# A change to a kernel

A Trainium2 kernel in raw Bass. Each change is traced through the code before it is run; then its result is given, and at the end why.

## The inputs

The reference program's inputs, by name, type and shape:

~~~text
x: float32 [8, 256, 128]
ctx_1024: float32 [8, 1601, 128]
mask_BxS2_bf0: bool [8, 1601]
g_xattn: float32 [1]
g_ffn: float32 [1]
L0_xattn_Wq: float32 [128, 1024]
L0_xattn_bq: float32 [1024]
L0_xattn_Wk: float32 [128, 1024]
L0_xattn_bk: float32 [1024]
L0_xattn_Wv: float32 [128, 1024]
L0_xattn_bv: float32 [1024]
L0_xattn_Wo: float32 [1024, 128]
L0_xattn_bo: float32 [128]
L0_ffn_W1: float32 [8, 128, 512]
L0_ffn_b1: float32 [8, 512]
L0_ffn_W2: float32 [8, 512, 128]
L0_ffn_b2: float32 [8, 128]
L0_ffn_Wr: float32 [128, 8]
L0_ffn_br: float32 [8]
~~~

## The kernel

This version passes the check below. Parts that the changes do not touch are left out, as marked.

~~~python
import concourse.bass as bass
from concourse import mybir
from contextlib import ExitStack
fp32 = mybir.dt.float32
bf16 = mybir.dt.bfloat16
i32 = mybir.dt.int32
u8 = mybir.dt.uint8
ALU = mybir.AluOpType
ACT = mybir.ActivationFunctionType
AX = mybir.AxisListType
P = 128
B, S, D = 8, 256, 128
SK = 1601
H, DK = 16, 64
# ... lines 15 to 17 left out
PAIRS = H // 2
FC = F // P
W3 = 3 * P
AHEAD = 3
SUMS = 2
SLOTS = 8
TSLOTS = 8
SHARED = B * PAIRS - 5
SCALE = DK ** -0.5
MASKED = -1e30 / SCALE
FLOOR = 5e29
# ... lines 29 to 39 left out
EARLY = ((B - 1) * S - E * (P - 1) + P - 1) // P
TURNS = (MT - EARLY) // RING
# ... lines 42 to 47 stand in the diff
    def up(self, instruction):
        instruction.then_inc(self.sem, 1)
        self.n += 1
    def wait(self):
        self.engine.wait_ge(self.sem, self.base + self.n)
# ... lines 53 to 57 left out
def settle(engine):
    engine.nop(nofuse=True)
def wait(engine, sem, value):
    if not isinstance(value, int) or value > 0:
        engine.wait_ge(sem, value)
def flamingo_layer(nc, x, ctx_in, mask, g_attn, g_ffn, wq, bq, wk, bk, wv, bv, wo, bo, w1, b1, w2, b2, wr, br, out):
    ctx = ExitStack()
    with ctx:
        def sb(name, shape, dt=fp32):
            return ctx.enter_context(nc.sbuf_tensor(name, shape, dt))
        def pb(name):
            return ctx.enter_context(nc.psum_tensor(name, [P, 512], fp32))
        def sem(name):
            return ctx.enter_context(nc.semaphore(name))
# ... lines 72 to 77 left out
        x_norm = sb("x_norm", [P, QT, D])
        ctx_now = sb("ctx_now", [P, QT, D])
        in_T = sb("in_T", [P, 2 * S])
        xT, cT = in_T[:, 0:S], in_T[:, S:2 * S]
        q_T = sb("q_T", [P, PAIRS, S])
# ... lines 83 to 89 stand in the diff
        row_sum = sb("row_sum", [P, SLOTS, QT])
        row_fix = sb("row_fix", [P, SLOTS, QT])
        row_inv = sb("row_inv", [P, SLOTS, QT])
        causal = sb("causal", [P, W3])
        mask_now = sb("mask_now", [P, W3])
# ... lines 95 to 112 left out
        NB = 3 * PAIRS + E * FC
        bias_rows = sb("bias_rows", [NB, P])
        bias_T = sb("bias_T", [P, NB])
# ... lines 116 to 125 left out
        ident = sb("ident", [P, P])
        before = sb("before", [P, P], bf16)
# ... lines 128 to 188 left out
        ps_s = [pb("ps_s0"), pb("ps_s1")]
        ps_t = [pb("ps_t0"), pb("ps_t1")]
        ps_o = pb("ps_o")
# ... lines 192 to 197 stand in the diff
        ps_wvo, ps_blind = ps_w[:, 0:D], ps_w[:, S:S + QT * B]
        ps_mean, ps_y = ps_w[:, 0:P], ps_w[:, P:P + D]
        kv_banks, q_banks = [ps_t[0], ps_t[1], ps_o], [ps_q, ps_kv, ps_w]
        ps_x = ps_s
        ps_h = ps_t
        ps_out = [ps_o, ps_kv]
# ... lines 204 to 216 left out
        xnorm_ready, ctxnow_ready = sem("xnorm_ready"), sem("ctxnow_ready")
        inT_done, inT_ready = sem("inT_done"), sem("inT_ready")
# ... lines 219 to 225 stand in the diff
        inv_ready, prob_ready = sem("inv_ready"), sem("prob_ready")
        probT_done, probT_kept, probT_act = sem("probT_done"), sem("probT_kept"), sem("probT_act")
        pv_done, oT_kept = sem("pv_done"), sem("oT_kept")
        wo_done, x2_ready = sem("wo_done"), sem("x2_ready")
# ... lines 230 to 236 left out
        wvT_done, wvT_kept, wvo_done, wvo_kept = sem("wvT_done"), sem("wvT_kept"), sem("wvo_done"), sem("wvo_kept")
        blind_ready, blind_kept = sem("blind_ready"), sem("blind_kept")
# ... lines 239 to 322 left out
        def _(pool):
# ... lines 324 to 347 left out
            g.tensor_scalar(e_less[:, :], iota_i[:, 0:E], -1000.0, None, ALU.add).then_inc(const_ready, 1)
# ... lines 349 to 367 left out
            def normalise(p, h, slot):
                if h == 0:
                    pool.wait_ge(inv_ready, p + 1)
                    settle(pool)
                for t, (lo, hi) in enumerate(((0, P), (P, W3))):
                    g.tensor_scalar(prob[:, slot, lo:hi], prob[:, slot, lo:hi], row_inv[:, slot, t:t + 1], 1.0,
                                    ALU.mult, ALU.mult).then_inc(prob_ready, 1)
            def sum_context(b):
                pool.wait_ge(ld_ctx, 32 * b + 32)
                g.tensor_tensor(ctx_buf[:, 0:6, :], ctx_buf[:, 0:6, :], ctx_buf[:, 6:12, :], ALU.add
                                ).then_inc(half_summed, 1)
                pool.wait_ge(half_summed, b + 1)
                g.tensor_tensor(ctx_buf[:, 9:12, :], ctx_buf[:, 0:3, :], ctx_buf[:, 3:6, :], ALU.add
                                ).then_inc(csum_ready, 1)
            def residual_of(b):
                wait(pool, x2_ready, 2 * b)
                pool.wait_ge(ld_x[1], 16)
                pool.wait_ge(y_kept, b + 1)
                g.tensor_tensor(residual[:, :, :], x_nat[:, bass.ds(b * QT, QT), :],
                                tg_bo[:, None, :].to_broadcast([P, QT, D]), ALU.add).then_inc(base_ready, 1)
                g.tensor_tensor(blind_y[:, :, :], tg_mean[:, None, :].to_broadcast([P, QT, D]),
                                blind_col[:, bass.ds(b, 1), :].rearrange("p o t -> p (o t)")[:, :, None].to_broadcast(
                                    [P, QT, D]), ALU.mult).then_inc(blindy_ready, 1)
                pool.wait_ge(base_ready, b + 1)
                pool.wait_ge(blindy_ready, b + 1)
                g.tensor_tensor(residual[:, :, :], residual[:, :, :], blind_y[:, :, :], ALU.add
                                ).then_inc(residual_ready, 1)
            def scatter(b, tiles=range(QT)):
                pool.wait_ge(slots_ready, b + 1)
                settle(pool)
                for t in tiles:
                    g.indirect_dma_start(out=sorted_rows[:, :],
                                         out_offset=bass.IndirectOffsetOnAxis(ap=slot_i[:, t:t + 1], axis=0),
                                         in_=rows[:, t, :], in_offset=None).then_inc(scattered, 16)
            def batch(b, first=False, last=False):
                for j in range(PAIRS):
# ... lines 404 to 425 stand in the diff
            pool.wait_ge(tg_ready, 1)
# ... lines 427 to 433 stand in the diff
                pool.wait_ge(out_ready, tile + 1)
                settle(pool)
# ... lines 436 to 453 left out
        def _(act):
            s = nc.scalar
            def context_now(b):
                act.wait_ge(ld_c[1], 16 * (B - 1))
                wait(act, inT_done, b)
                s.activation(ctx_now[:, :, :], ctx_nat[:, bass.ds(b * QT, QT), :], ACT.Copy
# ... lines 460 to 466 stand in the diff
                             bias=bias_T[:, j:j + 1]).then_inc(q_act, 1)
            def keep_kv(p, j, bank=ps_kv):
                act.wait_ge(kv_done, p - 1)
                s.activation(k_T[:, j, :], bank[:, 0:S], ACT.Identity,
                             bias=bias_T[:, PAIRS + j:PAIRS + j + 1]).then_inc(k_kept, 1)
                s.activation(v_nat[:, :, j * P:(j + 1) * P],
                             bank[:, S:2 * S].rearrange("p (t n) -> p t n", t=QT), ACT.Copy).then_inc(v_kept, 1)
            def keep_oT(b, p, j, done):
                act.wait_ge(pv_done, done)
# ... lines 476 to 489 stand in the diff
                s.activation(prob_T[:, slot % TSLOTS, :], ps_t[slot % 2][:, 0:W3], ACT.Copy).then_inc(probT_act, 1)
            def keep_wvT(half):
                act.wait_ge(wvT_done, half + 1)
                s.activation(wv_T[:, half * (PAIRS // 2):(half + 1) * (PAIRS // 2), :],
                             ps_w[:, :].rearrange("p (c n) -> p c n", n=P), ACT.Copy).then_inc(wvT_kept, 1)
            def keep_wvo():
                act.wait_ge(wvo_done, 1)
                s.activation(wvo[:, :], ps_wvo, ACT.Copy).then_inc(wvo_kept, 1)
                s.activation(blind_col[:, :, :], ps_blind.rearrange("p (t b) -> p b t", t=QT), ACT.Copy
                             ).then_inc(blind_kept, 1)
            def keep_mean(b):
                act.wait_ge(mean_done, b + 1)
                s.activation(ctx_mean[:, :], ps_mean, ACT.Copy).then_inc(mean_kept, 1)
            def keep_y(b):
                act.wait_ge(y_done, b + 1)
                wait(act, residual_ready, b)
                s.activation(tg_mean[:, :], ps_y, ACT.Identity, scale=tg[:, 0:1]).then_inc(y_kept, 1)
            def keep_x2T(b):
                act.wait_ge(x2T_done, b + 1)
# ... lines 509 to 537 stand in the diff
                    elif j % 2 == 1:
                        for i in (j - 1, j):
                            keep_oT(b, 8 * b + i, i, 8 * b + j + 1)
# ... lines 541 to 550 left out
                        for tile in range(2):
                            early_w1(tile)
# ... lines 553 to 560 stand in the diff
                expert = expert_of(tile)
                act.wait_ge(residual_ready, B)
                s.activation(w1_now[:, tile, :], packs[:, bass.ds(expert, 1), 0:W2_AT], ACT.Copy
                             ).then_inc(w1_early, 1)
            for i, b_ in enumerate((bq, bk, bv)):
# ... lines 566 to 569 left out
            s.activation(cT, ps_s[0][:, 0:S], ACT.Copy).then_inc(first_cT_ready, 1)
            act.wait_ge(biasT_done, 1)
            s.activation(bias_T[:, :], ps_w[:, 0:NB], ACT.Copy).then_inc(biasT_ready, 1)
            act.wait_ge(biasT_ready, 1)
            def first_k(j):
                act.wait_ge(k01_done, j + 1)
                s.activation(k_T[:, j, :], kv_banks[j][:, 0:S], ACT.Identity,
                             bias=bias_T[:, PAIRS + j:PAIRS + j + 1]).then_inc(k_kept, 1)
            def first_v(j):
                act.wait_ge(v01_done, 1)
                s.activation(v_nat[:, :, j * P:(j + 1) * P],
                             ps_o[:, j * S:(j + 1) * S].rearrange("p (t n) -> p t n", t=QT), ACT.Copy
                             ).then_inc(v_kept, 1)
            def last_q(j):
                act.wait_ge(q_done, j + 1)
# ... lines 585 to 591 left out
            s.activation(xT, ps_s[1][:, 0:S], ACT.Copy).then_inc(inT_ready, 1)
# ... lines 593 to 599 left out
            for j in range(4, PAIRS):
                keep_kv(j, j, kv_banks[(j - 2) % 3])
            exponentials(2)
            for j in range(PAIRS - 2, PAIRS):
                last_q(j)
            act.wait_ge(ld_small, 16 * 5)
# ... lines 606 to 612 stand in the diff
                s.activation(tile_T[:, r % 2, :], ps_x[r % 2][:, 0:P], ACT.Copy).then_inc(tileT_kept, 1)
            def keep_hidden(tile, r):
# ... lines 615 to 635 left out
        def _(dve):
# ... lines 637 to 673 left out
            def batch_scales(b, step):
                lo, hi = b * QT, (b + 1) * QT
# ... lines 676 to 680 left out
            def normalise_x(b):
                wait(dve, inT_done, b)
                for t in range(QT):
                    i = b * QT + t
                    v.tensor_scalar(x_norm[:, t, :], x_nat[:, bass.ds(i, 1), :], mv[:, bass.ds(i, 1), 0],
                                    rstd[:, bass.ds(i, 1)], ALU.subtract, ALU.mult).then_inc(xnorm_ready, 1)
            def mask_of(b):
                for lo, hi, keys in ((0, P, P), (P, W3, S)):
# ... lines 689 to 703 stand in the diff
                                     ALU.max))
            def invert_sums(p, slot):
                wait(dve, prob_ready, 4 * (p + 1) - 2 * SLOTS)
                n.wait()
                v.reciprocal(row_inv[:, slot:slot + 2, :], row_fix[:, slot:slot + 2, :]).then_inc(inv_ready, 1)
            def keep_probT(p, h, slot):
                head = 2 * p + h
# ... lines 711 to 716 stand in the diff
                    dve.wait_ge(wo_done, b + 1)
                    dve.wait_ge(residual_ready, b + 1)
                    wait(dve, scattered, 16 * QT * b)
                    for t in range(QT):
                        v.scalar_tensor_tensor(out=rows[:, t, 0:D], in0=bank[:, t * D:(t + 1) * D],
                                               scalar=tg[:, 0:1], in1=residual[:, t, :], op0=ALU.mult, op1=ALU.add
                                               ).then_inc(x2_ready, 1)
                    n.up(v.tensor_copy(rows[:, :, 2 * D].bitcast(i32), token_ids[:, bass.ds(b * QT, QT)]))
                elif step == 1:
                    dve.wait_ge(x2_ready, 2 * (b + 1))
# ... lines 727 to 743 left out
            def choose(b, step):
# ... lines 745 to 761 left out
                elif step == 5:
                    n.wait()
                    mine = pick[:, :, None].to_broadcast([P, QT, E])
                    v.tensor_tensor(choice_b[:, :, :], number, mine, ALU.is_equal).then_inc(choice_ready, 1)
                    n.up(v.tensor_tensor(choice[:, :, :], number, mine, ALU.is_equal))
            def place(b, step):
# ... lines 768 to 781 left out
            def sum_context(b):
                dve.wait_ge(csum_ready, b + 1)
                wait(dve, mean_done, b)
                v.reduce_sum(ctx_sum[:, :], ctx_buf[:, 9:13, :].rearrange("p j d -> p d j"), AX.X
                             ).then_inc(ctx_sum_ready, 1)
# ... lines 787 to 870 left out
            def early_w2(tile):
                if tile == 0:
                    dve.wait_ge(early_table_ready, 1)
                    dve.wait_ge(ld_ffn, 16 * (E + 2))
                    dve.wait_ge(q_done, 8 * B)
# ... lines 876 to 878 left out
            def between(b, j, at, first, last):
                here = 6 * j + at
                if first:
# ... lines 882 to 886 left out
                    if 30 <= here < 41:
                        norm_scales(2 * QT, NT, here - 30)
                    if 24 <= here < 26:
                        bias_columns(here - 24)
                    if here == 19:
                        sum_context(0)
# ... lines 893 to 908 stand in the diff
                for step in LAST_NORM.get(here, ()):
                    second_norm(b - 1, step)
                for step in LAST_CHOOSE.get(here, ()):
                    choose(b - 1, step)
                for step in LAST_PLACE.get(here, ()):
                    place(b - 1, step)
                for step in LAST_TABLE.get(here, ()):
                    early_table(step)
                if here == EMPTY_AT:
                    dve.wait_ge(empty_done, 1)
                    v.tensor_tensor(empty[0:E, :], ps_c[0], b2_s[:, :], ALU.add).then_inc(empty_kept, 1)
                    for q in range(1, P // QUAD):
                        v.tensor_copy(empty[q * QUAD:q * QUAD + E, :], ps_c[q]).then_inc(empty_kept, 1)
                if here == REST_AT:
                    dve.wait_ge(rest_done, 1)
                    v.tensor_tensor(rest[:, :], ps_rest, b2_s[:, :], ALU.add).then_inc(rest_ready, 1)
                if here in EARLY_W2:
                    early_w2(EARLY_W2.index(here))
# ... lines 927 to 935 stand in the diff
                    for h in range(2):
                        if ahead:
                            maximum(p + AHEAD, h, (2 * (j + AHEAD) + h) % SLOTS)
                        between(b, j, h, first, last)
# ... lines 940 to 948 stand in the diff
                        dve.wait_ge(max_ready, 4 * 8 * (b + 1))
                        mask_of(b + 1)
                    if first:
                        if j == 2:
                            n.up(v.tensor_copy(mask_f[:, :], mask_rows[:, :]))
# ... lines 954 to 959 stand in the diff
            for step in range(8):
                batch_scales(0, step)
            n.wait()
            normalise_x(0)
# ... lines 964 to 967 left out
            def first_q(j):
                dve.wait_ge(q_done, j + 1)
# ... lines 970 to 1005 left out
            batch(0, first=True)
            dve.wait_ge(ld_small, 16 * 5)
# ... lines 1008 to 1014 stand in the diff
                if part == 0:
# ... lines 1016 to 1026 left out
            def finish(tile, r):
                dve.wait_ge(y2_done, tile + 1)
                dve.wait_ge(based, tile + 1)
                v.scalar_tensor_tensor(out=tile_out[:, r, :], in0=ps_out[r % 2][:, 0:D], scalar=tg[:, 1:2],
                                       in1=tile_in[:, r, 0:D], op0=ALU.mult, op1=ALU.add).then_inc(out_ready, 1)
# ... lines 1032 to 1039 left out
            v.tensor_copy(x2_T[:, :], ps_w[:, S:2 * S]).then_inc(x2T_kept, 1)
# ... lines 1041 to 1072 left out
        def _(pe):
            t_ = nc.tensor
            def mm(out_, lhsT, rhs, start=True, stop=True, loose=False):
                return t_.matmul(out_, lhsT, rhs, start=start, stop=stop, skip_group_check=loose)
# ... lines 1077 to 1096 stand in the diff
                    all_q_kept(b - 1)
                else:
                    q_kept(b, j - 1)
                mm(ps_q[:, 0:S], wq_s[:, j * P:(j + 1) * P], xT).then_inc(q_done, 1)
            def keys_and_values(j, bank):
                mm(bank[:, 0:S], wk_s[:, j * P:(j + 1) * P], cT)
# ... lines 1103 to 1106 left out
            def project_kv(b, j):
                p = 8 * b + j
                pe.wait_ge(k_kept, p)
                pe.wait_ge(v_kept, p)
                keys_and_values(j, ps_kv)
            def first_k(j):
                mm(kv_banks[j][:, 0:S], wk_s[:, j * P:(j + 1) * P], cT).then_inc(k01_done, 1)
# ... lines 1114 to 1119 left out
            def first_kv(j):
                if j < 4:
                    pe.wait_ge(k_kept, j - 1)
                elif j == 4:
                    pe.wait_ge(v_kept, 2)
                    pe.wait_ge(ld_wk[1], 16)
                    pe.wait_ge(ld_wv[1], 16)
                else:
                    pe.wait_ge(k_kept, j - 2)
                    pe.wait_ge(v_kept, j - 2)
                keys_and_values(j, kv_banks[(j - 2) % 3])
            def first_q(j):
# ... lines 1132 to 1134 left out
                mm(q_banks[j % 3][:, 0:S], wq_s[:, j * P:(j + 1) * P], xT).then_inc(q_done, 1)
            def scores(p, j, b):
                pe.wait_ge(k_kept, p + 1)
# ... lines 1138 to 1143 left out
                wait(pe, max_ready, 4 * p)
                for t in range(QT):
                    for h in range(2):
                        mine = slice(h * DK, (h + 1) * DK)
# ... lines 1148 to 1153 stand in the diff
                if not isinstance(p, int) or p <= SHARED:
                    wait(pe, probT_kept, head - 1)
                elif h == 0:
                    pe.wait_ge(probT_kept, SHARED + p)
                else:
                    pe.wait_ge(probT_act, p - SHARED)
# ... lines 1160 to 1162 left out
                last.then_inc(probT_done, 1)
            def values(p, j, kept):
                if not isinstance(p, int) or p < SHARED:
                    pe.wait_ge(probT_kept, 2 * p + 2)
                else:
                    pe.wait_ge(probT_kept, SHARED + p + 1)
                    pe.wait_ge(probT_act, p - SHARED + 1)
                pe.wait_ge(v_kept, p + 1)
                wait(pe, oT_kept, kept)
                lo = j % 2 * S
                for t in range(QT):
                    for h in range(2):
                        slot = (2 * j + h) % TSLOTS
# ... lines 1176 to 1179 left out
            def output_projection(b):
                wait(pe, slots_ready, b)
                pe.wait_ge(y_kept, b + 1)
                for c in range(PAIRS):
                    if c >= PAIRS - 2:
                        pe.wait_ge(oT_kept, 8 * b + c + 1)
                    for t in range(QT):
                        last = mm(ps_w[:, t * P:(t + 1) * P], o_T[:, c, t * P:(t + 1) * P], wo_s[:, c, :],
                                  start=c + t == 0, stop=c == PAIRS - 1, loose=True)
                last.then_inc(wo_done, 1)
            def norm_transposes(b, upto):
                pe.wait_ge(rows_ready, 2 * b + 2)
                wait(pe, y_kept, upto)
                for t in range(QT):
                    last = t_.transpose(ps_w[:, S + t * P:S + (t + 1) * P], rows[:, t, D:2 * D], ident[:, :])
                last.then_inc(x2T_done, 1)
            def router(b):
                pe.wait_ge(x2T_kept, b + 1)
                for t in range(QT):
                    last = mm(ps_lg[:, t, :], x2_T[:, t * P:(t + 1) * P], wr_s[:, :])
                last.then_inc(logits_done, 1)
            def ranks(b):
                pe.wait_ge(choice_ready, b + 1)
                mm(ps_rk[:, 0, :], before[:, :], choice_b[:, 0, :])
                mm(ps_rk[:, 1, :], before[:, :], choice_b[:, 1, :], stop=False)
                mm(ps_rk[:, 1, :], ones_b[:, :], choice_b[:, 0, :], start=False)
                mm(ps_ct, ones_b[:, :], choice_b[:, 0, :], stop=False)
                mm(ps_ct, ones_b[:, :], choice_b[:, 1, :], start=False).then_inc(rank_done, 1)
# ... lines 1208 to 1222 left out
            def mean_of(b):
                pe.wait_ge(ctx_sum_ready, b + 1)
                wait(pe, x2_ready, 2 * b)
                mm(ps_mean, ctx_sum[:, :], mean_w[:, :]).then_inc(mean_done, 1)
            def mean_through_wvo(b):
                wait(pe, x2_ready, 2 * b)
                pe.wait_ge(mean_kept, b + 1)
                mm(ps_y, ctx_mean[:, :], wvo[:, :]).then_inc(y_done, 1)
# ... lines 1231 to 1240 left out
            def rest_product():
                pe.wait_ge(empty_kept, P // QUAD)
                mm(ps_rest, others_p[:, :], empty[:, :]).then_inc(rest_done, 1)
            def empty_products(half):
                if half == 0:
# ... lines 1246 to 1248 left out
                    pe.wait_ge(v_kept, 8 * B)
                for c in range(FC):
                    for q in range(P // QUAD):
                        e = half * (P // QUAD) + q
                        last = mm(ps_c[q], relu_col[:, e, c, :], w2_s[:, e, c, :], start=half + c == 0,
# ... lines 1254 to 1256 left out
            def tile_transpose(tile, r):
                pe.wait_ge(tile_loaded[r], 16 * (tile // RING) + 16)
# ... lines 1259 to 1276 stand in the diff
                        project_kv(b + 1, j - 2)
                    if first and 2 <= j < 4:
# ... lines 1279 to 1293 stand in the diff
                        if j == 2:
                            norm_transposes(b - 1, b + 1)
# ... lines 1296 to 1306 left out
                    elif first and j < 2:
                        values(p, j, p)
                    elif j % 2 == 1:
                        values(p - 1, j - 1, p - 1)
# ... lines 1311 to 1327 stand in the diff
            pe.wait_ge(ident_ready, 1)
            keep_busy(5)
            pe.wait_ge(ld_c[0], 16)
            for t in range(QT):
                last = t_.transpose(ps_s[0][:, t * P:(t + 1) * P], ctx_nat[:, t, :], ident[:, :])
# ... lines 1333 to 1335 left out
            t_.transpose(ps_w[:, 0:NB], bias_rows[:, :], ident[0:NB, 0:NB]).then_inc(biasT_done, 1)
# ... lines 1337 to 1344 left out
            pe.wait_ge(inT_ready, 1)
# ... lines 1346 to 1365 left out
            pe.wait_ge(v_kept, PAIRS - 1)
            for h in range(2):
                transpose_probs(0, h, h)
            pe.wait_ge(v_kept, PAIRS)
# ... lines 1370 to 1376 stand in the diff
                if early:
                    pe.wait_ge(w1_early, tile + 1)
# ... lines 1379 to 1447 left out
~~~

## The check

Each version is built for the chip and then run in the instruction-level simulator with its race detector on. The run must end, and the outputs must be finite and agree with the reference within bounds. A version can fail by a data race, a semaphore race, a deadlock, NaN or inf, wrong values, a read of memory that it has not written, or a refusal by the build. The simulator fills memory that was never written with NaN and refuses most reads of bytes that still belong to an earlier tile. The race detector takes semaphore waits and drains, with what follows from them, as order. Queue order serves between TensorE's matmuls and transposes, except in the row-tile case below; on another engine it does not order a compute instruction's write after an earlier compute instruction's read, whatever the distance. It also counts as data races, when nothing orders them, two engines on one PSUM bank and 32-partition quadrant, reads included; two matmuls from different row tiles of one tiling mode into one bank and quadrant; and two Pool instructions in which different Q7 cores both read or both write the same 16 partitions, the cores being counted from each operand's start partition. A wait on an engine's compute instruction covers its earlier compute instructions. Most reads of SBUF or PSUM bytes last written under another tensor's name are refused, padding included.

## Change 1, to the kernel above

~~~diff
--- before.py
+++ after.py
@@ -42,6 +42,8 @@
 NTILES = MT + 1
 assert (MT - EARLY) % RING == 0 and NTILES % RING == 0
 NOBODY = 1 << 20
+def a_pair(g):
+    return (2 * g + PAIRS - 2) % PAIRS
 class Count:
     def __init__(self, engine, sem):
         self.engine, self.sem, self.base, self.n = engine, sem, 0, 0
@@ -83,7 +85,6 @@
         k_T = sb("k_T", [P, PAIRS, S])
         v_nat = sb("v_nat", [P, QT, H * DK])
         o_T = sb("o_T", [P, PAIRS, S])
-        masked = sb("masked", [P, 2, W3])
         prob = sb("prob", [P, SLOTS, W3])
         prob_T = sb("prob_T", [P, TSLOTS, W3])
         neg_max = sb("neg_max", [P, SLOTS, QT])
@@ -192,6 +193,7 @@
         ps_q = pb("ps_q")
         ps_kv = pb("ps_kv")
         ps_w = pb("ps_w")
+        ps_s2 = [ps_kv[:, 0:S], ps_q[:, S:2 * S]]
         ps_lg = ps_w[:, 0:QT * E].rearrange("p (t e) -> p t e", e=E)
         ps_rk = ps_w[:, 0:QT * E].rearrange("p (t e) -> p t e", e=E)
         ps_ct = ps_w[:, QT * E:QT * E + E]
@@ -219,7 +221,7 @@
         first_cT_done, first_cT_ready = sem("first_cT_done"), sem("first_cT_ready")
         q_done, kv_done = sem("q_done"), sem("kv_done")
         k_kept, v_kept = sem("k_kept"), sem("v_kept")
-        q_act = sem("q_act")
+        q_act, q_dve = sem("q_act"), sem("q_dve")
         k01_done, v01_done = sem("k01_done"), sem("v01_done")
         q_first, q_last = sem("q_first"), sem("q_last")
         scores_done, max_ready, exp_done = sem("scores_done"), sem("max_ready"), sem("exp_done")
@@ -404,22 +406,31 @@
                     if not (last and j >= PAIRS - SUMS):
                         for h in range(2):
                             normalise(8 * b + j + SUMS, h, (2 * (j + SUMS) + h) % SLOTS)
-                    if j == (7 if first else 2 if last else 6):
+                    if j == (7 if first else 2):
                         if first:
                             pool.wait_ge(tgbo_ready, 1)
                             pool.wait_ge(blind_kept, 1)
                         residual_of(b)
-                    if j == 4 and not last:
+                    if first and j == 4:
                         sum_context(b + 1)
                     if last and j == 4:
                         pool.wait_ge(padded, 16 * (E + 1))
                         scatter(b - 1, [0])
                     if last and j == 5:
                         scatter(b - 1, [1])
-                    if j == 7 and not first and not last:
-                        scatter(b - 1)
                     if first and j == 0:
                         sum_context(0)
+            def loop_batch(b):
+                for g in range(PAIRS // 2):
+                    if g == 2:
+                        sum_context(b + 1)
+                    if g == 3:
+                        residual_of(b)
+                    for i in range(SUMS, SUMS + 2):
+                        for h in range(2):
+                            normalise(8 * b + 2 * g + i, h, (2 * (2 * g + i) + h) % SLOTS)
+                    if g == 3:
+                        scatter(b - 1)
             for j in range(SUMS):
                 for h in range(2):
                     normalise(j, h, 2 * j + h)
@@ -427,7 +438,7 @@
             g.tensor_scalar(tg_bo[:, :], bo_all[:, :], tg[:, 0:1], None, ALU.mult).then_inc(tgbo_ready, 1)
             batch(0, first=True)
             with pool.Fori(1, B - 1) as b:
-                batch(b)
+                loop_batch(b)
             batch(B - 1, last=True)
             out_rows = out.rearrange("b s d -> (b s) d")
             def store(tile, r):
@@ -460,7 +471,7 @@
                              ).then_inc(ctxnow_ready, 1)
             def keep_inT(b):
                 act.wait_ge(inT_done, b + 1)
-                s.activation(in_T[:, :], ps_q[:, :], ACT.Copy).then_inc(inT_ready, 1)
+                s.activation(in_T[:, :], ps_w[:, :], ACT.Copy).then_inc(inT_ready, 1)
             def keep_q(p, j, bank=ps_q):
                 act.wait_ge(q_done, p + 1)
                 s.activation(q_T[:, j, :], bank[:, 0:S], ACT.Identity,
@@ -476,14 +487,17 @@
                 wait(act, wo_done, b)
                 s.activation(o_T[:, j, :], ps_o[:, j % 2 * S:(j % 2 + 1) * S], ACT.Identity,
                              bias=bias_T[:, 2 * PAIRS + j:2 * PAIRS + j + 1]).then_inc(oT_kept, 1)
-            def exponential(p, h, slot):
+            def exponential(p, h, slot, count=None):
                 head = 2 * p + h
-                act.wait_ge(max_ready, 2 * head + 2)
-                wait(act, probT_done, head + 1 - SLOTS)
+                act.wait_ge(max_ready, 2 * head + 2 if count is None else count)
                 for t, (lo, hi) in enumerate(((0, P), (P, W3))):
-                    s.activation(prob[:, slot, lo:hi], masked[:, slot % 2, lo:hi], ACT.Exp,
+                    s.activation(prob[:, slot, lo:hi], prob[:, slot, lo:hi], ACT.Exp,
                                  bias=neg_max[:, slot, t:t + 1], scale=-1.0,
                                  accum_out=row_sum[:, slot, t:t + 1]).then_inc(exp_done, 1)
+            def two_exponentials(p, j, which):
+                for h in range(2):
+                    exponential(p + which, h, (2 * (j + which) + h) % SLOTS,
+                                4 * p + (7 + h if which else 4 + 2 * h))
             def keep_probT(p, slot):
                 act.wait_ge(probT_done, 2 * p + 2)
                 act.wait_ge(pv_done, p + 1 - TSLOTS // 2)
@@ -509,29 +523,33 @@
                 s.activation(x2_T[:, :], ps_w[:, S:2 * S], ACT.Copy).then_inc(x2T_kept, 1)
             def batch(b, first=False, last=False):
                 for j in range(PAIRS):
-                    if j == 0 and not last:
+                    if first and j == 0:
                         context_now(b + 1)
-                    if j == (2 if last else 4) and not first:
+                    if last and j == 2:
                         keep_x2T(b - 1)
                     if last and 8 * b + j + 1 >= SHARED and j < PAIRS - 1:
                         keep_probT(8 * b + j + 1, (2 * j + 3) % SLOTS)
-                    if not (last and j >= PAIRS - AHEAD):
+                    if last and j == 0:
+                        two_exponentials(8 * b + SUMS, SUMS, 0)
+                        keep_q(8 * b + PAIRS - 2, PAIRS - 2)
+                        keep_kv(8 * b + PAIRS - 2, PAIRS - 2)
+                        two_exponentials(8 * b + SUMS, SUMS, 1)
+                    elif not (last and j >= PAIRS - AHEAD) and not (first and j == PAIRS - 1):
                         for h in range(2):
                             exponential(8 * b + j + AHEAD, h, (2 * (j + AHEAD) + h) % SLOTS)
-                            if h == 0 and j < 2 and not first:
-                                keep_q(8 * b + PAIRS - 2 + j, PAIRS - 2 + j)
-                    if j < 2 and not first:
-                        keep_kv(8 * b + PAIRS - 2 + j, PAIRS - 2 + j)
+                    if last and j == 1:
+                        keep_kv(8 * b + PAIRS - 1, PAIRS - 1)
                     if j >= 2 and not last:
-                        keep_q(8 * (b + 1) + j - 2, j - 2)
+                        if j % 2 == 0:
+                            keep_q(8 * (b + 1) + j - 2, j - 2)
                         keep_kv(8 * (b + 1) + j - 2, j - 2)
                     if first and 2 <= j < 4:
                         keep_wvT(j - 2)
                     if first and j == 4:
                         keep_wvo()
-                    if j == (5 if first else 0 if last else 1):
+                    if j == (5 if first else 0):
                         keep_mean(b)
-                    if j == (6 if first else 1 if last else 2):
+                    if j == (6 if first else 1):
                         keep_y(b)
                     if last or first and j < 2:
                         keep_oT(b, 8 * b + j, j, 8 * b + j + 1)
@@ -553,8 +571,29 @@
                     if last and j == 6:
                         for tile in range(2, 5):
                             early_w1(tile)
-                    if j == (0 if first else 1) and not last:
+                    if first and j == 0:
                         keep_inT(b + 1)
+            def loop_batch(b):
+                for g in range(PAIRS // 2):
+                    j, p = 2 * g, 8 * b + 2 * g
+                    a = 8 * b + PAIRS - 2 + j
+                    if g == 0:
+                        context_now(b + 1)
+                    if g == 2:
+                        keep_y(b)
+                    keep_q(a, a_pair(g))
+                    keep_kv(a, a_pair(g))
+                    if g == 1:
+                        keep_mean(b)
+                    if g == 2:
+                        keep_x2T(b - 1)
+                    two_exponentials(p + SUMS, j + SUMS, 0)
+                    keep_kv(a + 1, a_pair(g) + 1)
+                    two_exponentials(p + SUMS, j + SUMS, 1)
+                    if g == 0:
+                        keep_inT(b + 1)
+                    for i in range(2):
+                        keep_oT(b, p + i, j + i, p + 2)
             def expert_of(tile):
                 return act.value_load(tile_expert[0:1, tile:tile + 1], min_val=0, max_val=E - 1)
             def early_w1(tile):
@@ -606,7 +645,7 @@
             s.activation(tg[:, :], gates[:, :], ACT.Tanh).then_inc(tg_ready, 1)
             batch(0, first=True)
             with act.Fori(1, B - 1) as b:
-                batch(b)
+                loop_batch(b)
             batch(B - 1, last=True)
             def keep_tileT(tile, r):
                 act.wait_ge(tileT_done, tile + 1)
@@ -689,15 +728,30 @@
                     n.up(v.scalar_tensor_tensor(out=mask_now[:, lo:hi], in0=mask_all[:, bass.ds(b, 1), 0:keys],
                                                 scalar=MASKED, in1=causal[:, lo:hi], op0=ALU.mult, op1=ALU.add))
                 n.wait()
+            def masked_maximum(slot, t, scores):
+                lo, hi = ((0, P), (P, W3))[t]
+                v.tensor_tensor_reduce(out=prob[:, slot, lo:hi], in0=scores, in1=mask_now[:, lo:hi], scale=-SCALE,
+                                       scalar=FLOOR, op0=ALU.add, op1=ALU.min,
+                                       accum_out=neg_max[:, slot, t:t + 1]).then_inc(max_ready, 1)
             def maximum(p, h, slot):
                 head = 2 * p + h
                 dve.wait_ge(scores_done, p + 1)
-                wait(dve, exp_done, 2 * (head - 1))
+                wait(dve, probT_done, head + 1 - SLOTS)
                 settle(dve)
                 for t, (lo, hi) in enumerate(((0, P), (P, W3))):
-                    v.tensor_tensor_reduce(out=masked[:, slot % 2, lo:hi], in0=ps_s[slot % 2][:, lo:hi],
-                                           in1=mask_now[:, lo:hi], scale=-SCALE, scalar=FLOOR, op0=ALU.add,
-                                           op1=ALU.min, accum_out=neg_max[:, slot, t:t + 1]).then_inc(max_ready, 1)
+                    masked_maximum(slot, t, ps_s[slot % 2][:, lo:hi])
+            def shared_maxima(p, j):
+                dve.wait_ge(scores_done, p + 2)
+                dve.wait_ge(probT_done, 2 * (p + 2) - SLOTS)
+                settle(dve)
+                for h in (1, 0):
+                    masked_maximum((2 * j + 2 + h) % SLOTS, 1, ps_s2[h])
+            def own_maxima(j, h):
+                for t, (lo, hi) in enumerate(((0, P), (P, W3))):
+                    masked_maximum((2 * j + h) % SLOTS, t, ps_s[h][:, lo:hi])
+            def short_maxima(j):
+                for h in range(2):
+                    masked_maximum((2 * j + 2 + h) % SLOTS, 0, ps_s[h][:, W3:W3 + P])
             def fix_sums(p, slot):
                 dve.wait_ge(exp_done, 4 * p + 4)
                 n.up(v.tensor_scalar(row_fix[:, slot:slot + 2, :], row_sum[:, slot:slot + 2, :], 1e-30, None,
@@ -711,6 +765,9 @@
                 dve.wait_ge(probT_done, head + 1)
                 wait(dve, pv_done, p + 1 - TSLOTS // 2)
                 v.tensor_copy(prob_T[:, slot % TSLOTS, :], ps_t[slot % 2][:, 0:W3]).then_inc(probT_kept, 1)
+            def keep_q(p, j):
+                dve.wait_ge(q_done, p + 1)
+                v.tensor_scalar(q_T[:, j, :], ps_q[:, 0:S], bias_T[:, j:j + 1], None, ALU.add).then_inc(q_dve, 1)
             def second_norm(b, step, bank=ps_w):
                 a, y, t_ = rs_a[:, 0:QT], rs_y[:, 0:QT], rs_t[:, 0:QT]
                 if step == 0:
@@ -893,16 +950,6 @@
                     if here == 46:
                         sum_context(b + 1)
                     return
-                if not last:
-                    if here == 46:
-                        sum_context(b + 1)
-                    if 4 <= here < 16:
-                        second_norm(b - 1, here - 4)
-                    if 30 <= here < 36:
-                        choose(b - 1, here - 30)
-                    if 38 <= here < 42:
-                        place(b - 1, here - 38)
-                    return
                 if here == 0:
                     n.wait()
                     v.tensor_copy(pad_at[:, :], next_row[0:1, :]).then_inc(pad_ready, 1)
@@ -927,9 +974,14 @@
             def batch(b, first=False, last=False):
                 for j in range(PAIRS):
                     p = 8 * b + j
-                    ahead = not (last and j >= PAIRS - AHEAD)
-                    if j == 0 and not last and not first:
-                        normalise_x(b + 1)
+                    ahead = not (last and (j == 0 or j >= PAIRS - AHEAD)) and not (first and j == PAIRS - 1)
+                    if last and j == 0:
+                        shared_maxima(p + SUMS, SUMS)
+                        for h in range(2):
+                            keep_probT(p, h, h)
+                        for h in range(2):
+                            own_maxima(SUMS, h)
+                        short_maxima(SUMS)
                     if not (last and j >= PAIRS - SUMS):
                         fix_sums(p + SUMS, 2 * (j + SUMS) % SLOTS)
                         invert_sums(p + SUMS, 2 * (j + SUMS) % SLOTS)
@@ -940,9 +992,13 @@
                     if first and j == 0:
                         normalise_x(1)
                     for h in range(2):
-                        if not (last and j == PAIRS - 1) and not (last and p + 1 >= SHARED and h == 1):
+                        if j < PAIRS - 1 and not (last and p + 1 >= SHARED and h == 1):
                             keep_probT(p + 1, h, (2 * j + 2 + h) % SLOTS)
                         between(b, j, 2 + h, first, last)
+                    if first and j >= 2 and j % 2 == 1:
+                        keep_q(8 * (b + 1) + j - 2, j - 2)
+                    if last and j == 1:
+                        keep_q(8 * b + PAIRS - 1, PAIRS - 1)
                     between(b, j, 4, first, last)
                     between(b, j, 5, first, last)
                     if j == PAIRS - AHEAD - 1 and not last:
@@ -954,6 +1010,36 @@
                             n.wait()
                             v.tensor_tensor_scan(blind[:, :], mask_f[:, :], mask_f[:, :], 1.0, ALU.min, ALU.min
                                                  ).then_inc(blind_ready, 1)
+            def loop_batch(b):
+                for g in range(PAIRS // 2):
+                    j, p = 2 * g, 8 * b + 2 * g
+                    shared_maxima(p + SUMS, j + SUMS)
+                    for h in range(2):
+                        keep_probT(p, h, (2 * j + h) % SLOTS)
+                    for h in range(2):
+                        own_maxima(j + SUMS, h)
+                    short_maxima(j + SUMS)
+                    for h in range(2):
+                        keep_probT(p + 1, h, (2 * j + 2 + h) % SLOTS)
+                    keep_q(8 * b + PAIRS - 1 + j, a_pair(g) + 1)
+                    if g == 3:
+                        for step in range(4):
+                            place(b - 1, step)
+                    fix_sums(p + SUMS, 2 * (j + SUMS) % SLOTS)
+                    invert_sums(p + SUMS, 2 * (j + SUMS) % SLOTS)
+                    if g == 0:
+                        normalise_x(b + 1)
+                    for step in ((0, 1, 2, 3, 4, 5), (6, 7, 8, 9, 10, 11), (), ())[g]:
+                        second_norm(b - 1, step)
+                    if g == 2:
+                        for step in range(6):
+                            choose(b - 1, step)
+                        dve.wait_ge(max_ready, 4 * 8 * (b + 1))
+                        mask_of(b + 1)
+                    if g == 3:
+                        sum_context(b + 1)
+                    fix_sums(p + AHEAD, 2 * (j + AHEAD) % SLOTS)
+                    invert_sums(p + AHEAD, 2 * (j + AHEAD) % SLOTS)
             dve.wait_ge(ld_x[0], 16)
             norm_stats(0)
             norm_sums(0)
@@ -1008,7 +1094,7 @@
             dve.wait_ge(const_ready, CONSTS)
             with dve.Fori(1, B - 1) as b:
                 n.enter(b - 1, PER_BATCH)
-                batch(b)
+                loop_batch(b)
                 n.leave(B - 2)
             batch(B - 1, last=True)
             def weights_of(tile, r, part):
@@ -1077,20 +1163,24 @@
             def input_transposes(b):
                 pe.wait_ge(xnorm_ready, 2 * b + 2)
                 pe.wait_ge(ctxnow_ready, b)
-                all_q_kept(b - 1)
+                if isinstance(b, int) and b == 1:
+                    all_q_kept(0)
+                else:
+                    pe.wait_ge(x2_ready, 2 * (b - 1))
                 for t in range(QT):
-                    t_.transpose(ps_q[:, t * P:(t + 1) * P], x_norm[:, t, :], ident[:, :])
+                    t_.transpose(ps_w[:, t * P:(t + 1) * P], x_norm[:, t, :], ident[:, :])
                 for t in range(QT):
-                    last = t_.transpose(ps_q[:, S + t * P:S + (t + 1) * P], ctx_now[:, t, :], ident[:, :])
+                    last = t_.transpose(ps_w[:, S + t * P:S + (t + 1) * P], ctx_now[:, t, :], ident[:, :])
                 last.then_inc(inT_done, 1)
             def all_q_kept(b):
                 if isinstance(b, int) and b == 0:
                     pe.wait_ge(q_first, PAIRS - 2)
                     pe.wait_ge(q_last, 2)
                 else:
-                    pe.wait_ge(q_act, PAIRS * b)
+                    pe.wait_ge(q_act, PAIRS // 2 * b)
+                    pe.wait_ge(q_dve, PAIRS // 2 * b)
             def q_kept(b, j):
-                pe.wait_ge(q_act, PAIRS * (b - 1) + j + 1)
+                pe.wait_ge(q_dve if j % 2 else q_act, PAIRS // 2 * (b - 1) + j // 2 + 1)
             def project_q(b, j):
                 if j == 0:
                     pe.wait_ge(inT_ready, b + 1)
@@ -1148,6 +1238,24 @@
                         last = mm(ps_s[h][:, t * P:t * S + (t + 1) * P - t * P], q_T[mine, j, t * P:(t + 1) * P],
                                   k_T[mine, j, 0:(t + 1) * P])
                 last.then_inc(scores_done, 1)
+            def score(out_, j, h, t):
+                mine = slice(h * DK, (h + 1) * DK)
+                return mm(out_, q_T[mine, j, t * P:(t + 1) * P], k_T[mine, j, 0:(t + 1) * P])
+            def two_scores(p, j, b, nb, nj):
+                pe.wait_ge(k_kept, p + 2)
+                for i in range(2):
+                    q_kept(b, j + i)
+                pe.wait_ge(max_ready, 4 * p)
+                for i, lo in ((0, 0), (1, W3)):
+                    for h in range(2):
+                        score(ps_s[h][:, lo:lo + P], j + i, h, 0)
+                for h in range(2):
+                    score(ps_s[h][:, P:W3], j, h, 1)
+                pe.wait_ge(k_kept, p + 4)
+                pe.wait_ge(v_kept, p + 4)
+                q_kept(nb, nj)
+                for h in range(2):
+                    score(ps_s2[h], j + 1, h, 1).then_inc(scores_done, 1)
             def transpose_probs(p, h, slot):
                 head = 2 * p + h
                 pe.wait_ge(prob_ready, 2 * head + 2)
@@ -1259,18 +1367,25 @@
                 wait(pe, tileT_kept, tile - 1)
                 t_.transpose(ps_x[r % 2][:, 0:P], tile_in[:, r, D:2 * D], ident[:, :]).then_inc(tileT_done, 1)
             def batch(b, first=False, last=False):
+                if last:
+                    for h in range(2):
+                        transpose_probs(8 * b, h, h)
                 for j in range(PAIRS):
                     p = 8 * b + j
-                    if not (last and j >= PAIRS - AHEAD):
+                    if not (last and (j == 0 or j >= PAIRS - AHEAD)) and not (first and j == PAIRS - 1):
                         scores(p + AHEAD, (j + AHEAD) % PAIRS, b + (j + AHEAD) // PAIRS)
                     if last and j == PAIRS - 2:
                         for _ in range(FILL):
                             mm(ps_kv[:, 0:P], ident[:, :], ident[:, :])
                     for h in range(2):
-                        if not (last and j == PAIRS - 1):
+                        if j < PAIRS - 1:
                             transpose_probs(p + 1, h, (2 * j + 2 + h) % SLOTS)
-                    if j < 2 and not first:
+                    if last and j < 2:
+                        if j == 0:
+                            pe.wait_ge(max_ready, 4 * (p + SUMS) + 1)
                         project_q(b, PAIRS - 2 + j)
+                        if j == 0:
+                            pe.wait_ge(max_ready, 4 * (p + SUMS) + 2)
                         project_kv(b, PAIRS - 2 + j)
                     if j >= 2 and not last:
                         project_q(b + 1, j - 2)
@@ -1279,15 +1394,12 @@
                         wv_transposes(j - 2)
                     if first and j == 4:
                         wv_through_wo()
-                    if j == (5 if first else 1) and not last:
-                        if first:
-                            pe.wait_ge(wvo_kept, 1)
-                            pe.wait_ge(blind_kept, 1)
+                    if first and j == 5:
+                        pe.wait_ge(wvo_kept, 1)
+                        pe.wait_ge(blind_kept, 1)
                         mean_of(b)
-                    if j == (6 if first else 1 if last else 2):
+                    if j == (6 if first else 1):
                         mean_through_wvo(b)
-                    if j == 6 and not first and not last:
-                        ranks(b - 1)
                     if last:
                         if j == 3:
                             ranks(b - 1)
@@ -1311,17 +1423,44 @@
                         values(p, j, p - 1)
                     if last and j == 2:
                         router(b - 1)
-                    if j == (0 if first else 1) and not last:
+                    if first and j == 0:
                         input_transposes(b + 1)
-                    if j == 3 and not first and not last:
-                        norm_transposes(b - 1, b + 1)
-                    if j == 4 and not first and not last:
-                        router(b - 1)
                 if last:
                     tile_transpose(0, 0)
                     last_projection(PAIRS - 1)
                 else:
+                    two_scores(8 * (b + 1) + SUMS, SUMS, b + 1, b + 1, PAIRS - SUMS - 1)
                     output_projection(b)
+            def loop_batch(b):
+                for g in range(PAIRS // 2):
+                    j, p = 2 * g, 8 * b + 2 * g
+                    nb, a = (b, PAIRS - 2) if g == 0 else (b + 1, j - 2)
+                    for h in range(2):
+                        transpose_probs(p, h, (2 * j + h) % SLOTS)
+                    if g == 2:
+                        mean_through_wvo(b)
+                    pe.wait_ge(max_ready, 4 * (p + SUMS) + 1)
+                    project_q(nb, a)
+                    pe.wait_ge(max_ready, 4 * (p + SUMS) + 2)
+                    project_kv(nb, a)
+                    if g == 1:
+                        mean_of(b)
+                    if g == 2:
+                        norm_transposes(b - 1, b + 1)
+                    if g == 3:
+                        ranks(b - 1)
+                    project_q(nb, a + 1)
+                    for h in range(2):
+                        transpose_probs(p + 1, h, (2 * j + 2 + h) % SLOTS)
+                    project_kv(nb, a + 1)
+                    if g == 2:
+                        router(b - 1)
+                    for i in range(2):
+                        values(p + i, j + i, p)
+                    two_scores(p + 4, (j + 4) % PAIRS, b + (j + 4) // PAIRS, nb, a + 1)
+                    if g == 0:
+                        input_transposes(b + 1)
+                output_projection(b)
             def keep_busy(times):
                 for _ in range(times):
                     mm(ps_q[:, 0:P], ident[:, :], ident[:, :])
@@ -1370,7 +1509,7 @@
             batch(0, first=True)
             pe.wait_ge(ld_small, 16 * 5)
             with pe.Fori(1, B - 1) as b:
-                batch(b)
+                loop_batch(b)
             batch(B - 1, last=True)
             def first_product(tile, r, early=False):
                 pe.wait_ge(tileT_kept, tile + 1)
~~~

### Trace

1. Hunks in order.
- `a_pair(g)`: 6, 0, 2, 4 for g = 0..3.
- `masked` goes; scores are staged in `prob`.
- `ps_s2` = `ps_kv[:, 0:256]`, `ps_q[:, 256:512]`; new semaphore `q_dve`.
- Pool, ACT, DVE and PE each get a `loop_batch` of four double pairs for b = 1..6; `batch` keeps only the first and last batches.
- ACT `keep_inT` reads `ps_w`; `exponential` works in place and drops its `probT_done` wait.
- DVE gets `shared_maxima`, `own_maxima`, `short_maxima`, `keep_q`.
- PE `input_transposes` writes `ps_w`; `q_kept` splits by parity; `two_scores` is new.

2. Score layout. `two_scores` writes `ps_s[h]` at 0:128 and 384:512 (t=0 of both pairs) and at 128:384 (t=1 of the first). The second pair's t=1 has 256 columns and goes to `ps_s2[h]`. Each `ps_s` bank's 512 columns are exactly filled. Head 0 (rows 0-63) goes to `ps_s[0]` and `ps_kv`, head 1 to `ps_s[1]` and `ps_q`. No row tile pair shares a bank; projections into `ps_kv` and `ps_q` use all 128 rows, another mode.

3. Hand-over from the first batch. `scores` runs for j = 0..6, reaching pair 9, so `scores_done` is 10. `two_scores(10, 2, 1, 1, 5)` waits `k_kept` 12, `max_ready` 40 (pairs 0..9), then `k_kept` and `v_kept` 14 (pairs through 13), then `q_kept(1, 5)` = `q_dve` 3. ACT keeps q for 0, 2, 4 and DVE for 1, 3, 5, three each. All reachable. Two increments make `scores_done` 12, which `shared_maxima(10)` awaits.

4. Can PE overwrite `ps_q` or `ps_kv` under the DVE read? `shared_maxima` reads h=1 first, so `max_ready` 41 means `ps_q` is read and 42 means `ps_kv`. PE waits `4 * (p + SUMS) + 1` before `project_q` and `+ 2` before `project_kv`, with p = 8: 41 and 42. Closed. ACT's `keep_q(a)` follows `q_done`; the next projection waits `q_kept(nb, a)`; DVE's read follows that product. Thus ACT and DVE never meet in `ps_q`. Back in `two_scores` at g=0, `k_kept` p+8 covers pair a+1 = p+7, and `q_dve` = 4(b-1)+4 covers q 7.

5. Exponential counts. From 40: shared 42, own h0 44, own h1 46, short 47 and 48. `4 * p + (7 + h if which else 4 + 2 * h)` gives 44, 46, 47, 48 with p = 10. Correct. In the last batch base 232 gives the same steps, and `scores(60)` waits 240, which `short_maxima` reaches.

6. In-place `prob`. Does DVE overwrite a slot still wanted? `maximum` waits `probT_done` at head+1-8. `shared_maxima(10)` waits 16: pairs 6 and 7, previous users of slots 4..7, are transposed at first-batch j = 5, 6. At g=1, p=12 needs 20, and pairs 8, 9 are transposed in g=0. That wait also follows the old Exp, the sum fix, the inverse and the Pool multiply, so `neg_max` and `row_sum` are free. The `exp_done` wait guarded `masked` only.

7. `ps_w` for input transposes. First batch: `all_q_kept(0)` frees the last q banks; `keep_inT(1)` reads `ps_w`, and `project_q(1, 0)` waits `inT_ready` 2 before `wv_transposes` is issued. Loop g=0: the transpose for b+1 waits `x2_ready` 2b, meaning DVE has taken projection b-1 out of `ps_w`. At g=1 `project_q(b+1, 0)` waits `inT_ready` b+2 ahead of `mean_of`. Then `mean_kept`, `y_kept` b+1, `x2T_kept` b, `choice_ready` b and `slots_ready` b order the mean, y, x2 transpose, router, ranks and output projection. Each reader is done before the next writer.

8. Is there a cycle at g=0? PE transposes pair 8 from probabilities normalised in the first batch. DVE runs shared, `keep_probT(8)`, own, short. ACT runs `keep_q(14)`, `keep_kv(14)`, two exponentials, `keep_kv(15)`, two more. PE makes q 15, transposes 9, kv 15, values 8 and 9, scores, then waits `x2_ready` 2. DVE reaches `normalise_x(2)` and `second_norm(0, 0)` needing `wo_done` 1 and `residual_ready` 1, both from the first batch. ACT's `keep_inT` comes after everything PE needs before its transposes. No cycle.

9. g=1 to g=3. `keep_y` leads ACT at g=2 and PE's `mean_through_wvo` precedes the projection, so they agree. `norm_transposes` needs `rows_ready` 2b, from steps finished at g=1. `choose` at g=2 awaits the router, which waits only for `keep_x2T`. `ranks` comes before q a+1, while DVE places after `keep_q`; consistent. Pool's `residual_of(b)` at g=3 has `y_kept` b+1 from g=2, and `scatter(b-1)` follows the placement.

10. `v_nat`, `k_T`, `q_T` overwrites. At g, ACT overwrites V pairs j-2 and j-1 after its earlier `keep_oT` waited `pv_done` for them; at g=0, pairs 6 and 7 were consumed in the previous batch. K and q overwrites follow products that PE issued after the old scores; a wait on the later TensorE product covers those reads. `ps_o` halves are rewritten only after `oT_kept` p.

11. DVE's own count. Per batch there are still eight `fix_sums`, one `mask_of`, 12 norm, 6 choose and 4 place steps, so `PER_BATCH` holds. The mask changes at g=2 after `max_ready` 32(b+1), exactly when pairs 6 and 7 end. Does running norm steps back to back lose a same-engine wait? The Trainium skill says for VectorE that a same-engine read-after-write needs a semaphore; the step bodies are mostly left out, though step 5 of `choose` opens with `n.wait()`.

12. Last batch. `transpose_probs(56)` and `two_scores(58)` precede its `j` loop; DVE runs shared 58, keeps 56, own, short; q 62 goes to ACT and q 63 to DVE. `q_kept(7, 6)` is `q_act` 28: 24 plus 4. Scatter 6 remains there. Remaining uses of `q_act` in left-out lines cannot be judged.

13. Operand legality. `keep_q` has one PSUM input and a [P, 1] pointer scalar; the maxima have one PSUM and one SBUF input. Pool touches no PSUM.

14. Weighing. The printed counts close on first, middle and last trips. The riskiest access is PE's rewrite of `ps_kv` and `ps_q` around the shared scores, closed by the `max_ready` +1/+2 waits and by `k_kept`, `v_kept` and `q_kept` in `two_scores`. Residual risk lies in the unseen norm and placement steps. A pass is forecast.

Verdict before the run: it passes the check (chance of passing: 77 in 100).

### Result

The version passed the check. It also gave the right result on a Trainium2 chip.

## Why change 1 passed

A near version failed with a data race:

~~~text
PsumBankConflict: PSUM bank conflict (core 0): PE WRITE(ps_kv) and the earlier PE WRITE(ps_kv) both use PSUM bank 6, partitions 0-31, and nothing orders them: the earlier instruction is PE instruction #218 and engine PE is only synchronized with PE instructions through #204. PSUM collision: two Tensor Engine matmuls from different row tiles (stationary operands at SBUF partitions 64 and 0, tiling mode 64x128) write the same PSUM bank quadrant (partitions 0-127 and 0-127) without ordering. The PE array runs different row tiles of one tiling mode concurrently; on trn2 this is NRT error 1004 (PSUM_COLLISION) at 4 or more fp32 columns per matmul and silently wrong sums at 1-2 columns.
[cut]
~~~

From that version to this one (the hunks that bear on the fault; 4 others are left out):

~~~diff
--- before.py
+++ after.py
@@ -194,5 +194,5 @@
         ps_kv = pb("ps_kv")
         ps_w = pb("ps_w")
-        ps_s2 = ps_kv
+        ps_s2 = [ps_kv[:, 0:S], ps_q[:, S:2 * S]]
         ps_lg = ps_w[:, 0:QT * E].rearrange("p (t e) -> p t e", e=E)
         ps_rk = ps_w[:, 0:QT * E].rearrange("p (t e) -> p t e", e=E)
@@ -472,5 +472,5 @@
             def keep_inT(b):
                 act.wait_ge(inT_done, b + 1)
-                s.activation(in_T[:, :], ps_q[:, :], ACT.Copy).then_inc(inT_ready, 1)
+                s.activation(in_T[:, :], ps_w[:, :], ACT.Copy).then_inc(inT_ready, 1)
             def keep_q(p, j, bank=ps_q):
                 act.wait_ge(q_done, p + 1)
@@ -745,6 +745,6 @@
                 dve.wait_ge(probT_done, 2 * (p + 2) - SLOTS)
                 settle(dve)
-                for h in range(2):
-                    masked_maximum((2 * j + 2 + h) % SLOTS, 1, ps_s2[:, h * S:(h + 1) * S])
+                for h in (1, 0):
+                    masked_maximum((2 * j + 2 + h) % SLOTS, 1, ps_s2[h])
             def own_maxima(j, h):
                 for t, (lo, hi) in enumerate(((0, P), (P, W3))):
@@ -1164,9 +1164,12 @@
                 pe.wait_ge(xnorm_ready, 2 * b + 2)
                 pe.wait_ge(ctxnow_ready, b)
-                all_q_kept(b - 1)
+                if isinstance(b, int) and b == 1:
+                    all_q_kept(0)
+                else:
+                    pe.wait_ge(x2_ready, 2 * (b - 1))
                 for t in range(QT):
-                    t_.transpose(ps_q[:, t * P:(t + 1) * P], x_norm[:, t, :], ident[:, :])
+                    t_.transpose(ps_w[:, t * P:(t + 1) * P], x_norm[:, t, :], ident[:, :])
                 for t in range(QT):
-                    last = t_.transpose(ps_q[:, S + t * P:S + (t + 1) * P], ctx_now[:, t, :], ident[:, :])
+                    last = t_.transpose(ps_w[:, S + t * P:S + (t + 1) * P], ctx_now[:, t, :], ident[:, :])
                 last.then_inc(inT_done, 1)
             def all_q_kept(b):
@@ -1247,10 +1250,11 @@
                     for h in range(2):
                         score(ps_s[h][:, lo:lo + P], j + i, h, 0)
+                for h in range(2):
+                    score(ps_s[h][:, P:W3], j, h, 1)
                 pe.wait_ge(k_kept, p + 4)
                 pe.wait_ge(v_kept, p + 4)
-                score(ps_s[0][:, P:W3], j, 0, 1)
-                score(ps_s2[:, S:2 * S], j + 1, 1, 1)
-                score(ps_s2[:, 0:S], j + 1, 0, 1).then_inc(scores_done, 1)
-                score(ps_s[1][:, P:W3], j, 1, 1).then_inc(scores_done, 1)
+                q_kept(nb, nj)
+                for h in range(2):
+                    score(ps_s2[h], j + 1, h, 1).then_inc(scores_done, 1)
             def transpose_probs(p, h, slot):
                 head = 2 * p + h
@@ -1378,4 +1382,6 @@
                             transpose_probs(p + 1, h, (2 * j + 2 + h) % SLOTS)
                     if last and j < 2:
+                        if j == 0:
+                            pe.wait_ge(max_ready, 4 * (p + SUMS) + 1)
                         project_q(b, PAIRS - 2 + j)
                         if j == 0:
@@ -1432,11 +1438,12 @@
                     for h in range(2):
                         transpose_probs(p, h, (2 * j + h) % SLOTS)
-                    if g == 1:
-                        mean_of(b)
                     if g == 2:
                         mean_through_wvo(b)
+                    pe.wait_ge(max_ready, 4 * (p + SUMS) + 1)
                     project_q(nb, a)
                     pe.wait_ge(max_ready, 4 * (p + SUMS) + 2)
                     project_kv(nb, a)
+                    if g == 1:
+                        mean_of(b)
                     if g == 2:
                         norm_transposes(b - 1, b + 1)
~~~

The easiest place to break was the second pair's t=1 scores. `score` takes rows `mine`, so head 0 has its stationary operand at partition 0 and head 1 at partition 64. These are two row tiles of one tiling mode. The PSUM skill page and the message agree that such writes must not share a bank and quadrant unordered; TensorE issue order does not suffice there.

The near version set `ps_s2 = ps_kv` and issued `score(ps_s2[:, S:2 * S], j + 1, 1, 1)`, then `score(ps_s2[:, 0:S], j + 1, 0, 1)`. Disjoint columns did not help. The message names `ps_kv`, partitions 64 and 0, mode 64x128. It gives instruction #218 without its source line, but these two products are the likely pair.

Here `ps_s2 = [ps_kv[:, 0:S], ps_q[:, S:2 * S]]` gives each head its own bank, as `ps_s[h]` does for the other scores.

Borrowing `ps_q` needed more order. `q_kept(nb, nj)` precedes the score. `for h in (1, 0)` reads `ps_q` first, so `max_ready` +1 releases `project_q` and +2 releases `project_kv`. The input transposes, which filled all of `ps_q`, moved to `ps_w`.

The trace in hindsight. Step 2 decided the case: "No row tile pair shares a bank". Step 4 closes the cost of that layout; its counts 41 and 42 recount from p = 8, SUMS = 2. Step 5's 44, 46, 47, 48 and step 6's 16 and 20 also hold. Step 11 rested on left-out step bodies, step 9 partly on left-out `rows_ready` and placement lines, and step 12 left unseen `q_act` uses open. The simulator pass settles these doubts for the check; the right result on the chip is reported separately.

To carry over. When matmuls on 64-row halves of the operands are packed into a shared PSUM bank, check that unordered products from different row tiles of one tiling mode do not share a bank and quadrant, even if their columns are disjoint. Then check that each borrowed bank is released by its reader before its usual writer.
